# A change to a kernel

A Trainium2 kernel in Tile. Each change is traced through the code before it is run; then its result is given, and at the end why.

## The inputs

From the reference program:

~~~python
kernel_name = 'mk_adj_resnorm_d2_adj_512_70ba11'
def setup_inputs(seed: int = 0):
    np.random.seed(seed)
    _w = jnp.asarray
    def _rec_inputs():
        import jax
        import jax.numpy as jnp
        _gk = jax.random.key(seed)
        x = -0.0005207 + 1.001 * jax.random.normal(jax.random.fold_in(_gk, 1), (64, 256, 512), jnp.float32)
        _a = jax.random.bernoulli(jax.random.fold_in(_gk, 2), 0.0625, (64, 256, 256))
        _a = jnp.logical_or(_a, jnp.eye(256, dtype=bool))
        _af = _a.astype(jnp.float32)
        adj = _af
        _nm = jnp.ones((64, 256), dtype=bool)
        nodemask = _nm
        return x, adj, nodemask
    x, adj, nodemask = _rec_inputs()
    def _L0_gnn_setup():
        import jax, jax.numpy as jnp
        import numpy as np
        N = 4096
        F_IN = 512
        UNITS = 64
        HEADS = 8
        NEG_BIG = -10000000000.0
        key = jax.random.key(seed)
        ks = jax.random.split(key, 7)
        X = jax.random.normal(ks[0], (1, N, F_IN), dtype=jnp.float32)
        A = (jax.random.uniform(ks[1], (1, N, N)) < 0.008).astype(jnp.float32)
        A = jnp.maximum(A, jnp.eye(N, dtype=jnp.float32)[None])
        glorot = lambda k, shp: jax.random.uniform(k, shp, jnp.float32, -1.0, 1.0) * jnp.sqrt(6.0 / (shp[-2] + shp[-1]))
        W = glorot(ks[2], (HEADS, F_IN, UNITS))
        b = jnp.zeros((HEADS, UNITS), dtype=jnp.float32)
        a_self = glorot(ks[3], (HEADS, UNITS, 1))[..., 0]
        a_neigh = glorot(ks[4], (HEADS, UNITS, 1))[..., 0]
        return {'X': X, 'A': A, 'W': W, 'b': b, 'a_self': a_self, 'a_neigh': a_neigh}
    _L0_gnn_all = _L0_gnn_setup()
    _L0_gnn_in = {k: v for k, v in _L0_gnn_all.items() if k in ('W', 'b', 'a_self', 'a_neigh', )}
    del _L0_gnn_all
    def _L1_gnn_setup():
        import jax, jax.numpy as jnp
        import numpy as np
        HEADS = 8
        DIM_HEAD = 64
        LA = 0.33
        LD = 0.33
        LG = 0.33
        key = jax.random.key(seed)
        ks = jax.random.split(key, 6)
        B, N, D = (4, 1024, 512)
        inner = HEADS * DIM_HEAD
        x = jax.random.normal(ks[0], (B, N, D), jnp.float32)
        mask = jax.random.uniform(ks[1], (B, N)) < 0.9
        adjacency_mat = (jax.random.uniform(ks[2], (B, N, N)) < 0.05).astype(jnp.float32)
        distance_mat = jax.random.uniform(ks[3], (B, N, N), jnp.float32) * 5.0
        W_qkv = jax.random.normal(ks[4], (D, inner * 3), jnp.float32) * 0.02
        W_out = jax.random.normal(ks[5], (inner, D), jnp.float32) * 0.02
        b_out = jnp.zeros((D,), jnp.float32)
        return {'x': x, 'mask': mask, 'adjacency_mat': adjacency_mat, 'distance_mat': distance_mat, 'W_qkv': W_qkv, 'W_out': W_out, 'b_out': b_out}
    _L1_gnn_all = _L1_gnn_setup()
    _L1_gnn_in = {k: v for k, v in _L1_gnn_all.items() if k in ('W_qkv', 'W_out', 'b_out', )}
    del _L1_gnn_all
    return {
        "x": x,
        "adj": adj,
        "nodemask": nodemask,
        "L0_gnn_W": _L0_gnn_in["W"],
        "L0_gnn_b": _L0_gnn_in["b"],
        "L0_gnn_a_self": _L0_gnn_in["a_self"],
        "L0_gnn_a_neigh": _L0_gnn_in["a_neigh"],
        "L1_gnn_W_qkv": _L1_gnn_in["W_qkv"],
        "L1_gnn_W_out": _L1_gnn_in["W_out"],
        "L1_gnn_b_out": _L1_gnn_in["b_out"],
    }
~~~

## The kernel

This version passes the check below.

~~~python
from contextlib import ExitStack
import concourse.bass as bass
import concourse.tile as tile
from concourse import mybir
from concourse.masks import make_identity
from concourse._compat import with_exitstack
FT = mybir.dt.float32
U8 = mybir.dt.uint8
AF = mybir.ActivationFunctionType
ALU = mybir.AluOpType
AX = mybir.AxisListType
@with_exitstack
def kernel_body(
    ctx: ExitStack,
    tc: tile.TileContext,
    x: bass.AP,
    adj: bass.AP,
    nodemask: bass.AP,
    w0: bass.AP,
    b0: bass.AP,
    a_self: bass.AP,
    a_neigh: bass.AP,
    w_qkv: bass.AP,
    w_out: bass.AP,
    b_out: bass.AP,
    out: bass.AP,
):
    nc = tc.nc
    P = 128
    NB, N, F = x.shape
    H, _, U = w0.shape
    T = N // P
    C = F // P
    HG = H // 2
    UA = U + 1
    NEG = 1e10
    HIDE = 2.0**100
    TINY = 1e-30
    LA = 0.33
    L_BOTH = 0.33
    EPS = 1e-5
    consts = ctx.enter_context(tc.tile_pool(name="consts", bufs=1))
    io = ctx.enter_context(tc.tile_pool(name="io", bufs=3))
    work = ctx.enter_context(tc.tile_pool(name="work", bufs=2))
    small = ctx.enter_context(tc.tile_pool(name="small", bufs=4))
    dram = ctx.enter_context(
        tc.tile_pool(name="dram", bufs=3, space=bass.MemoryType.DRAM)
    )
    psum = ctx.enter_context(
        tc.tile_pool(name="psum", bufs=2, space=bass.MemoryType.PSUM)
    )
    def ps_tile(shape, name):
        return psum.tile(shape, FT, tag="mm", name=name, bufs=4)
    matmul = nc.tensor.matmul
    def transpose(dst, src):
        nc.tensor.transpose(dst, src, ident[: src.shape[0], : src.shape[0]])
    traced, last = set(), {}
    def in_order():
        new = []
        for ins in reversed(nc.cur_bb.bb.instructions):
            if ins.name in traced:
                break
            traced.add(ins.name)
            new.append(ins)
        for ins in reversed(new):
            if ins.engine == mybir.EngineType.SP:
                continue
            if ins.engine in last:
                tc.add_manual_dep(
                    ins,
                    last[ins.engine],
                    mybir.DependencyInfo(
                        mybir.DependencyClass.NoSync, mybir.DependencyReason.DATA
                    ),
                    reason="order of the source",
                )
            last[ins.engine] = ins.name
    X, ADJ, MROW = {}, {}, {}
    def load(b):
        X[b] = io.tile([P, T, F], FT, tag="x", name=f"x_{b}", bufs=3)
        nc.sync.dma_start(X[b], x[b].rearrange("(t p) f -> p t f", p=P))
        ADJ[b] = io.tile([P, T, N], FT, tag="adj", name=f"adj_{b}", bufs=3)
        nc.sync.dma_start(ADJ[b], adj[b].rearrange("(t p) n -> p t n", p=P))
        MROW[b] = io.tile([P, N], U8, tag="mask", name=f"mask_{b}", bufs=4)
        nc.sync.dma_start(MROW[b], nodemask[b].partition_broadcast(P))
    load(0)
    w0_sb = consts.tile([P, C, H, U], FT, name="w0_sb")
    for c in range(C):
        nc.sync.dma_start(
            w0_sb[:, c], w0[:, c * P : (c + 1) * P, :].rearrange("h p u -> p h u")
        )
    mask_sb = io.tile([NB, N], U8, tag="mask", name="mask_sb", bufs=4)
    nc.sync.dma_start(mask_sb, nodemask)
    b0_bc = consts.tile([P, F], FT, name="b0_bc")
    nc.scalar.dma_start(b0_bc, b0.rearrange("h u -> (h u)").partition_broadcast(P))
    bo_bc = consts.tile([P, F], FT, name="bo_bc")
    nc.scalar.dma_start(bo_bc, b_out.partition_broadcast(P))
    wqkv_sb = consts.tile([P, C, 3, H, U], FT, name="wqkv_sb")
    for c in range(C):
        for s in range(3):
            nc.scalar.dma_start(
                wqkv_sb[:, c, s],
                w_qkv[c * P : (c + 1) * P, :].rearrange(
                    "p (h s u) -> p s h u", s=3, u=U
                )[:, s],
            )
    wo_sb = consts.tile([P, C, F], FT, name="wo_sb")
    nc.scalar.dma_start(wo_sb, w_out.rearrange("(c p) f -> p c f", p=P))
    ident = consts.tile([P, P], FT, name="ident")
    make_identity(nc, ident)
    eps = consts.tile([P, 1], FT, name="eps")
    nc.vector.memset(eps, EPS)
    neg = consts.tile([P, 1], FT, name="neg")
    nc.vector.memset(neg, -NEG)
    ones = consts.tile([P, P // 4], FT, name="ones")
    nc.vector.memset(ones, 1.0 / LA)
    mhalf = consts.tile([P, T], FT, name="mhalf")
    nc.vector.memset(mhalf, -0.5)
    wa = consts.tile([P, C, 2, H], FT, name="wa")
    for s, a in enumerate((a_self, a_neigh)):
        a_bc = work.tile([P, H, U], FT, tag="oT", name=f"a_bc_{s}", bufs=1)
        nc.sync.dma_start(
            a_bc.rearrange("p h u -> p (h u)"),
            a.rearrange("h u -> (h u)").partition_broadcast(P),
        )
        for c in range(C):
            prod = work.tile([P, H, U], FT, tag="o", name=f"prod_{c}_{s}", bufs=1)
            nc.vector.tensor_mul(prod, w0_sb[:, c], a_bc)
            nc.vector.tensor_reduce(wa[:, c, s], prod, AX.X, ALU.add)
    for c in range(C):
        nc.vector.tensor_scalar_mul(wqkv_sb[:, c, 0], wqkv_sb[:, c, 0], U**-0.5)
    maskf = work.tile([NB, N], FT, tag="far", name="maskf", bufs=1)
    nc.vector.tensor_copy(maskf, mask_sb)
    pm = ps_tile([P, T, NB], "pm")
    for t in range(T):
        transpose(pm[:, t, :], maskf[:, t * P : (t + 1) * P])
    hide = consts.tile([P, T, NB], FT, name="hide")
    nc.vector.tensor_scalar(hide, pm, -1.0, HIDE, op0=ALU.add, op1=ALU.mult)
    m33 = consts.tile([P, T, NB], FT, name="m33")
    nc.vector.tensor_scalar_mul(m33, pm, L_BOTH)
    def transposed(src, dst, b, what):
        def one(t):
            pt = ps_tile([P, C, P], f"pt_{what}_{b}_{t}")
            for c in range(C):
                transpose(pt[:, c, :], src[:, t, c * P : (c + 1) * P])
            nc.scalar.copy(dst[:, :, t * P : (t + 1) * P], pt)
        return one
    def weighted(g, t, weights, v, b, what):
        av = ps_tile([P, HG, UA], f"av_{what}_{b}_{g}_{t}")
        for k in range(HG):
            h = g * HG + k
            for j in range(T):
                matmul(
                    av[:, k, :],
                    weights[h][:, j, t * P : (t + 1) * P],
                    v[:, j, h, :],
                    start=(j == 0),
                    stop=(j == T - 1),
                )
        return av
    def layernorm(dst, src, b, what):
        mv = small.tile([P, T, 2], FT, tag="mv", name=f"mv_{what}_{b}")
        for t in range(T):
            st = small.tile([P, 6], FT, tag="st", name=f"st_{what}_{b}_{t}")
            nc.vector.bn_stats(st, src[:, t, :])
            nc.vector.bn_aggr(mv[:, t, :], st)
        rstd = small.tile([P, T], FT, tag="rstd", name=f"rstd_{what}_{b}")
        nc.gpsimd.tensor_scalar_add(rstd, mv[:, :, 1], EPS)
        nc.gpsimd.tensor_tensor(rstd, rstd, mhalf, op=ALU.pow)
        shift = small.tile([P, T], FT, tag="shift", name=f"shift_{what}_{b}")
        nc.vector.scalar_tensor_tensor(
            shift, mv[:, :, 0], -1.0, rstd, op0=ALU.mult, op1=ALU.mult
        )
        for t in range(T):
            nc.scalar.activation(
                dst[:, t, :],
                src[:, t, :],
                AF.Identity,
                bias=shift[:, t : t + 1],
                scale=rstd[:, t : t + 1],
            )
    V0, GB, CCOL, AT, CT, MF = {}, {}, {}, {}, {}, {}
    def proj0(b):
        xT = work.tile([P, C, N], FT, tag="xT", name=f"xT_{b}")
        feat = work.tile([P, T, H, U], FT, tag="feat", name=f"feat_{b}", bufs=1)
        V0[b] = work.tile([P, T, H, UA], FT, tag="v0", name=f"v0_{b}")
        GB[b] = work.tile([P, H, N + 1], FT, tag="gb", name=f"gb_{b}", bufs=1)
        AT[b] = work.tile([P, T, N], FT, tag="at", name=f"at_{b}")
        CT[b] = work.tile([P, T, N], FT, tag="ct", name=f"ct_{b}", bufs=4)
        ecol = small.tile([P, T, 2, H], FT, tag="ecol", name=f"ecol_{b}", bufs=2)
        CCOL[b] = small.tile([P, T, H], FT, tag="ccol", name=f"ccol_{b}", bufs=2)
        wcol = small.tile([P, T, H], FT, tag="wcol", name=f"wcol_{b}", bufs=2)
        tr = transposed(X[b], xT, b, "x")
        def adjacency():
            pa = ps_tile([P, T, N], f"pa_{b}")
            for j in range(T):
                for t in range(T):
                    transpose(
                        pa[:, j, t * P : (t + 1) * P],
                        ADJ[b][:, t, j * P : (j + 1) * P],
                    )
            far = work.tile([P, T, N], FT, tag="far", name=f"far_{b}", bufs=1)
            nc.scalar.activation(far, pa, AF.Exp, scale=-1.0)
            nc.scalar.activation(AT[b], pa, AF.Exp, bias=neg, scale=NEG)
            nc.vector.tensor_add(CT[b], pa, far)
            mrow = MF[b] = small.tile([P, N], FT, tag="mf", name=f"mf_{b}", bufs=3)
            nc.gpsimd.tensor_copy(mrow, MROW[b])
            for j in range(T):
                nc.vector.scalar_tensor_tensor(
                    CT[b][:, j, :],
                    CT[b][:, j, :],
                    m33[:, j, b : b + 1],
                    mrow,
                    op0=ALU.mult,
                    op1=ALU.mult,
                )
            even = work.tile([P, N], FT, tag="far", name=f"even_{b}", bufs=1)
            nc.gpsimd.tensor_scalar(
                even, mrow, -LA / N, LA / N, op0=ALU.mult, op1=ALU.add
            )
            for j in range(T):
                nc.gpsimd.tensor_add(CT[b][:, j, :], CT[b][:, j, :], even)
        def logits():
            pe = ps_tile([P, T, 2 * H], f"pe_{b}")
            for t in range(T):
                for c in range(C):
                    matmul(
                        pe[:, t, :],
                        xT[:, c, t * P : (t + 1) * P],
                        wa[:, c].rearrange("p s h -> p (s h)"),
                        start=(c == 0),
                        stop=(c == C - 1),
                    )
            nc.vector.tensor_copy(ecol.rearrange("p t s h -> p t (s h)"), pe)
        def rows():
            pr = ps_tile([H, 2, N], f"pr_{b}")
            for s in range(2):
                for t in range(T):
                    transpose(pr[:, s, t * P : (t + 1) * P], ecol[:, t, s, :])
            grow = small.tile([H, N + 1], FT, tag="grow", name=f"grow_{b}", bufs=2)
            nb = small.tile([H, 1], FT, tag="nb", name=f"nb_{b}", bufs=2)
            nc.vector.tensor_reduce(grow[:, N : N + 1], pr[:, 1, :], AX.X, ALU.max)
            nc.vector.tensor_scalar_mul(nb, grow[:, N : N + 1], -0.8)
            nc.scalar.activation(
                grow[:, :N], pr[:, 0, :], AF.Exp, bias=nb, scale=-0.8
            )
            nc.vector.tensor_scalar(
                grow[:, :N], grow[:, :N], 1.0, TINY, op0=ALU.min, op1=ALU.max
            )
            gs = dram.tile([H, N + 1], FT, tag="gs", name=f"gs_{b}")
            nc.sync.dma_start(gs, grow)
            nc.sync.dma_start(
                GB[b].rearrange("p h n -> p (h n)"),
                gs.rearrange("h n -> (h n)").partition_broadcast(P),
            )
        def columns():
            nd = small.tile([P, T, H], FT, tag="nd", name=f"nd_{b}", bufs=2)
            nc.vector.tensor_sub(
                nd,
                ecol[:, :, 1, :],
                GB[b][:, :, N].unsqueeze(1).to_broadcast([P, T, H]),
            )
            nc.scalar.activation(CCOL[b], nd, AF.Exp, scale=0.8)
            nc.scalar.activation(wcol, nd, AF.Exp, scale=0.2)
        def features(t):
            pf = ps_tile([P, F], f"pf_{b}_{t}")
            for c in range(C):
                matmul(
                    pf,
                    xT[:, c, t * P : (t + 1) * P],
                    w0_sb[:, c].rearrange("p h u -> p (h u)"),
                    start=(c == 0),
                    stop=(c == C - 1),
                )
            nc.scalar.copy(feat[:, t].rearrange("p h u -> p (h u)"), pf)
        def scaled(t):
            nc.gpsimd.tensor_mul(
                V0[b][:, t, :, :U],
                feat[:, t],
                wcol[:, t, :].unsqueeze(2).to_broadcast([P, H, U]),
            )
            nc.gpsimd.tensor_copy(V0[b][:, t, :, U], wcol[:, t, :])
        return dict(
            xT=tr,
            logits=logits,
            rows=rows,
            columns=columns,
            adjacency=adjacency,
            features=features,
            scaled=scaled,
        )
    X1 = {}
    def attend0(b):
        o = work.tile([P, T, F], FT, tag="o", name=f"o0_{b}", bufs=1)
        X1[b] = io.tile([P, T, F], FT, tag="x1", name=f"x1_{b}", bufs=3)
        pT = {}
        def weights(h):
            pT[h] = work.tile([P, T, N], FT, tag="pT", name=f"pT_{b}_{h}", bufs=8)
            for j in range(T):
                nc.vector.scalar_tensor_tensor(
                    pT[h][:, j, :],
                    GB[b][:, h, :N],
                    CCOL[b][:, j, h : h + 1],
                    AT[b][:, j, :],
                    op0=ALU.max,
                    op1=ALU.mult,
                )
        def values(g, t):
            av = weighted(g, t, pT, V0[b], b, "h0")
            rec = small.tile([P, HG], FT, tag="rec", name=f"rec0_{b}_{g}_{t}")
            nc.vector.reciprocal(rec, av[:, :, U])
            s = slice(g * HG * U, (g + 1) * HG * U)
            nc.vector.tensor_mul(
                o[:, t, s].rearrange("p (h u) -> p h u", u=U),
                av[:, :, :U],
                rec.unsqueeze(2).to_broadcast([P, HG, U]),
            )
            nc.gpsimd.tensor_add(o[:, t, s], o[:, t, s], b0_bc[:, s])
        def end():
            for t in range(T):
                nc.vector.scalar_tensor_tensor(
                    o[:, t, :], o[:, t, :], 0.0, X[b][:, t, :], op0=ALU.max, op1=ALU.add
                )
            layernorm(X1[b], o, b, "l0")
            X.pop(b)
        return dict(weights=weights, values=values, end=end)
    QK, V1 = {}, {}
    def proj1(b):
        hT = work.tile([P, C, N], FT, tag="xT", name=f"hT_{b}")
        QK[b] = work.tile([P, HG, 2, N], FT, tag="qk", name=f"qk_{b}", bufs=1)
        V1[b] = work.tile([P, T, H, U], FT, tag="v1", name=f"v1_{b}")
        tr = transposed(X1[b], hT, b, "h")
        def qk(g):
            pq = ps_tile([P, 2, N], f"pq_{b}_{g}")
            for s in range(2):
                for c in range(C):
                    matmul(
                        pq[:, s, :],
                        wqkv_sb[:, c, s, 2 * g : 2 * g + 2, :].rearrange(
                            "p h u -> p (h u)"
                        ),
                        hT[:, c, :],
                        start=(c == 0),
                        stop=(c == C - 1),
                    )
            nc.scalar.copy(QK[b][:, g], pq)
        def values(t):
            pv = ps_tile([P, F], f"pv_{b}_{t}")
            for c in range(C):
                matmul(
                    pv,
                    hT[:, c, t * P : (t + 1) * P],
                    wqkv_sb[:, c, 2].rearrange("p h u -> p (h u)"),
                    start=(c == 0),
                    stop=(c == C - 1),
                )
            nc.scalar.copy(V1[b][:, t].rearrange("p h u -> p (h u)"), pv)
        return dict(hT=tr, qk=qk, values=values)
    PROBS, REC = {}, {}
    def softmax1(b):
        PROBS[b] = [
            work.tile([P, 2, T, N], FT, tag="p", name=f"p_{b}_{g}", bufs=6)
            for g in range(HG)
        ]
        REC[b] = work.tile([P, 4, 2, N], FT, tag="rb", name=f"rb_{b}", bufs=1)
        both = {}
        def scores(g):
            pz = psum.tile([P, 2, T, N], FT, tag="sc", name=f"pz_{b}_{g}", bufs=2)
            for j in range(T):
                for r in range(2):
                    rows = slice(r * U, (r + 1) * U)
                    matmul(
                        pz[:, r, j, :],
                        QK[b][rows, g, 1, j * P : (j + 1) * P],
                        QK[b][rows, g, 0, :],
                        start=True,
                        stop=True,
                    )
            p = PROBS[b][g]
            for j in range(T):
                nc.scalar.activation(
                    p[:, :, j, :], pz[:, :, j, :], AF.Exp, bias=hide[:, j, b : b + 1]
                )
            both[g] = work.tile([P, 2, N], FT, tag="both", name=f"both_{b}_{g}", bufs=3)
            nc.vector.scalar_tensor_tensor(
                both[g], p[:, :, 0, :], TINY, p[:, :, 1, :], op0=ALU.add, op1=ALU.add
            )
        def sums(pd, g):
            for r in range(2):
                k = 2 * (g % 2) + r
                matmul(
                    pd[k * 32 : (k + 1) * 32, g // 2, :],
                    ones,
                    both[g][:, r, :],
                    start=True,
                    stop=True,
                    tile_position=(0, 32 * k),
                )
        def reciprocals():
            pd = ps_tile([P, 2, N], f"pd_{b}")
            for g in range(HG):
                sums(pd, g)
            rec = work.tile([P, 2, N], FT, tag="rec1", name=f"rec1_{b}", bufs=1)
            nc.vector.reciprocal(rec, pd)
            nc.vector.tensor_mul(
                rec, rec, MF[b].unsqueeze(1).to_broadcast([P, 2, N])
            )
            rs = dram.tile([4, 2, N], FT, tag="rs", name=f"rs_{b}")
            nc.sync.dma_start(rs, rec[0:P:32])
            nc.sync.dma_start(
                REC[b].rearrange("p k g n -> p (k g n)"),
                rs.rearrange("k g n -> (k g n)").partition_broadcast(P),
            )
        return dict(scores=scores, reciprocals=reciprocals)
    def attend1(b):
        oT = work.tile([P, C, N], FT, tag="oT", name=f"oT_{b}", bufs=1)
        av = {}
        def weights(g):
            p = PROBS[b][g]
            for r in range(2):
                k = 2 * (g % 2) + r
                nc.gpsimd.tensor_mul(
                    p[:, r],
                    p[:, r],
                    REC[b][:, k, g // 2, :].unsqueeze(1).to_broadcast([P, T, N]),
                )
                nc.vector.tensor_add(p[:, r], p[:, r], CT[b])
        def values(g):
            if g % 2 == 0:
                av[0] = ps_tile([P, 2, N], f"av1_{b}_{g}")
            for j in range(T):
                for r in range(2):
                    matmul(
                        av[0][r * U : (r + 1) * U, g % 2, :],
                        V1[b][:, j, 2 * g + r, :],
                        PROBS[b][g][:, r, j, :],
                        start=(j == 0),
                        stop=(j == T - 1),
                    )
            if g % 2 == 1:
                nc.scalar.copy(oT[:, g - 1 : g + 1, :], av[0])
        def residual():
            for t in range(T):
                nc.gpsimd.tensor_add(X1[b][:, t, :], X1[b][:, t, :], bo_bc)
        def project(t):
            po = ps_tile([P, F], f"po_{b}_{t}")
            for c in range(C):
                matmul(
                    po,
                    oT[:, c, t * P : (t + 1) * P],
                    wo_sb[:, c, :],
                    start=(c == 0),
                    stop=(c == C - 1),
                )
            nc.vector.tensor_add(X1[b][:, t, :], po, X1[b][:, t, :])
        def end():
            layernorm(X1[b], X1[b], b, "l1")
            nc.sync.dma_start(out[b].rearrange("(t p) f -> p t f", p=P), X1[b])
        return dict(
            weights=weights, residual=residual, values=values, project=project, end=end
        )
    stages = dict(
        proj0=proj0, attend0=attend0, proj1=proj1, softmax1=softmax1, attend1=attend1
    )
    S = {}
    def do(stage, b, step, *args):
        if 0 <= b < NB:
            if (stage, b) not in S:
                S[stage, b] = stages[stage](b)
            S[stage, b][step](*args)
            in_order()
    def attention0_beside_projections1(b):
        do("proj1", b - 1, "qk", 0)
        do("attend0", b, "weights", 4)
        do("attend0", b, "weights", 5)
        do("attend1", b - 2, "weights", 0)
        do("proj1", b - 1, "qk", 1)
        do("attend0", b, "weights", 6)
        do("attend0", b, "weights", 7)
        do("attend0", b, "values", 0, 0)
        do("attend1", b - 2, "weights", 1)
        do("proj1", b - 1, "qk", 2)
        do("attend0", b, "values", 0, 1)
        do("attend1", b - 2, "weights", 2)
        do("proj1", b - 1, "qk", 3)
        do("attend0", b, "values", 1, 0)
        do("attend1", b - 2, "weights", 3)
        do("proj1", b - 1, "values", 0)
        do("attend0", b, "values", 1, 1)
        do("proj0", b + 1, "xT", 0)
        do("proj0", b + 1, "xT", 1)
        do("attend0", b, "end")
        do("attend1", b - 2, "residual")
        do("proj1", b - 1, "values", 1)
    def attention1_beside_projections0(b):
        for g in range(HG):
            do("attend1", b - 2, "values", g)
        do("softmax1", b - 1, "scores", 0)
        do("softmax1", b - 1, "scores", 1)
        do("proj0", b + 1, "logits")
        do("proj0", b + 1, "features", 0)
        do("softmax1", b - 1, "scores", 2)
        do("softmax1", b - 1, "scores", 3)
        do("proj0", b + 1, "rows")
        do("attend1", b - 2, "project", 0)
        do("proj0", b + 1, "adjacency")
        do("softmax1", b - 1, "reciprocals")
        do("proj0", b + 1, "features", 1)
        do("proj1", b, "hT", 0)
        do("proj1", b, "hT", 1)
        do("proj0", b + 1, "columns")
        for t in range(T):
            do("proj0", b + 1, "scaled", t)
        do("attend1", b - 2, "project", 1)
        do("attend1", b - 2, "end")
        for h in range(HG):
            do("attend0", b + 1, "weights", h)
    if NB > 1:
        load(1)
    for b in range(-1, NB + 2):
        if 0 <= b and b + 2 < NB:
            load(b + 2)
        attention0_beside_projections1(b)
        attention1_beside_projections0(b)
_INS = [
    "x",
    "adj",
    "nodemask",
    "L0_gnn_W",
    "L0_gnn_b",
    "L0_gnn_a_self",
    "L0_gnn_a_neigh",
    "L1_gnn_W_qkv",
    "L1_gnn_W_out",
    "L1_gnn_b_out",
]
def kernel(**inputs):
    import numpy as _np
    import concourse.bacc as _bacc
    import concourse.tile as _tile
    from concourse import mybir as _mybir
    from concourse.bass_utils import run_bass_kernel_spmd as _run
    nc = _bacc.Bacc("TRN2", target_bir_lowering=False, num_devices=1)
    arrays, args = {}, []
    for name in _INS:
        a = _np.ascontiguousarray(inputs[name])
        if a.dtype == _np.bool_:
            a = a.view(_np.uint8)
        arrays[f"in_{name}_dram"] = a
        args.append(
            nc.dram_tensor(
                f"in_{name}_dram",
                a.shape,
                _mybir.dt.from_np(a.dtype),
                kind="ExternalInput",
            ).ap()
        )
    args.append(
        nc.dram_tensor(
            "out_0_dram", inputs["x"].shape, _mybir.dt.float32, kind="ExternalOutput"
        ).ap()
    )
    with _tile.TileContext(nc) as tc:
        kernel_body(tc, *args)
    r = _run(nc, [arrays], core_ids=[0])
    return r.results[0]["out_0_dram"]
~~~

## The check

Each version is built for the chip and then run in the instruction-level simulator with its race detector on. The run must end, and the outputs must be finite and agree with the reference within bounds. A version can fail by a data race, a semaphore race, a deadlock, NaN or inf, wrong values, a read of memory that it has not written, or a refusal by the build. The simulator fills memory that was never written with NaN and refuses most reads of bytes that still belong to an earlier tile. Tile gives a tile its slot at its first write; tiles of one tag take their slots in the order in which the code first writes them, while other ready work may be reordered; a deadlock over slots is found when the kernel is built.

## Change 1, to the kernel above

~~~diff
--- before.py
+++ after.py
@@ -85,27 +85,46 @@
         nc.sync.dma_start(MROW[b], nodemask[b].partition_broadcast(P))
     load(0)
     w0_sb = consts.tile([P, C, H, U], FT, name="w0_sb")
+    a_bc = [
+        work.tile([P, H, U], FT, tag=tag, name=f"a_bc_{tag}", bufs=bufs)
+        for tag, bufs in (("oT", 1), ("p", 7))
+    ]
+    mask_sb = io.tile([NB, N], U8, tag="mask", name="mask_sb", bufs=4)
     for c in range(C):
         nc.sync.dma_start(
             w0_sb[:, c], w0[:, c * P : (c + 1) * P, :].rearrange("h p u -> p h u")
         )
-    mask_sb = io.tile([NB, N], U8, tag="mask", name="mask_sb", bufs=4)
-    nc.sync.dma_start(mask_sb, nodemask)
+        if c == 0:
+            nc.sync.dma_start(mask_sb, nodemask)
+            for a, dst in zip((a_self, a_neigh), a_bc):
+                nc.sync.dma_start(
+                    dst.rearrange("p h u -> p (h u)"),
+                    a.rearrange("h u -> (h u)").partition_broadcast(P),
+                )
     b0_bc = consts.tile([P, F], FT, name="b0_bc")
-    nc.scalar.dma_start(b0_bc, b0.rearrange("h u -> (h u)").partition_broadcast(P))
-    bo_bc = consts.tile([P, F], FT, name="bo_bc")
-    nc.scalar.dma_start(bo_bc, b_out.partition_broadcast(P))
+    nc.sync.dma_start(b0_bc, b0.rearrange("h u -> (h u)").partition_broadcast(P))
+    if NB > 1:
+        load(1)
     wqkv_sb = consts.tile([P, C, 3, H, U], FT, name="wqkv_sb")
-    for c in range(C):
-        for s in range(3):
-            nc.scalar.dma_start(
+    for s in range(3):
+        for c in range(C):
+            nc.sync.dma_start(
                 wqkv_sb[:, c, s],
                 w_qkv[c * P : (c + 1) * P, :].rearrange(
                     "p (h s u) -> p s h u", s=3, u=U
                 )[:, s],
             )
+    KG = P // (N // 16)
+    rowmask = consts.tile([P, NB, 16], U8, name="rowmask")
+    for k in range(KG):
+        nc.sync.dma_start(
+            rowmask[k * P // KG : (k + 1) * P // KG],
+            nodemask.rearrange("b (n c) -> n b c", c=16),
+        )
+    bo_bc = consts.tile([P, F], FT, name="bo_bc")
+    nc.sync.dma_start(bo_bc, b_out.partition_broadcast(P))
     wo_sb = consts.tile([P, C, F], FT, name="wo_sb")
-    nc.scalar.dma_start(wo_sb, w_out.rearrange("(c p) f -> p c f", p=P))
+    nc.sync.dma_start(wo_sb, w_out.rearrange("(c p) f -> p c f", p=P))
     ident = consts.tile([P, P], FT, name="ident")
     make_identity(nc, ident)
     eps = consts.tile([P, 1], FT, name="eps")
@@ -116,19 +135,6 @@
     nc.vector.memset(ones, 1.0 / LA)
     mhalf = consts.tile([P, T], FT, name="mhalf")
     nc.vector.memset(mhalf, -0.5)
-    wa = consts.tile([P, C, 2, H], FT, name="wa")
-    for s, a in enumerate((a_self, a_neigh)):
-        a_bc = work.tile([P, H, U], FT, tag="oT", name=f"a_bc_{s}", bufs=1)
-        nc.sync.dma_start(
-            a_bc.rearrange("p h u -> p (h u)"),
-            a.rearrange("h u -> (h u)").partition_broadcast(P),
-        )
-        for c in range(C):
-            prod = work.tile([P, H, U], FT, tag="o", name=f"prod_{c}_{s}", bufs=1)
-            nc.vector.tensor_mul(prod, w0_sb[:, c], a_bc)
-            nc.vector.tensor_reduce(wa[:, c, s], prod, AX.X, ALU.add)
-    for c in range(C):
-        nc.vector.tensor_scalar_mul(wqkv_sb[:, c, 0], wqkv_sb[:, c, 0], U**-0.5)
     maskf = work.tile([NB, N], FT, tag="far", name="maskf", bufs=1)
     nc.vector.tensor_copy(maskf, mask_sb)
     pm = ps_tile([P, T, NB], "pm")
@@ -138,6 +144,15 @@
     nc.vector.tensor_scalar(hide, pm, -1.0, HIDE, op0=ALU.add, op1=ALU.mult)
     m33 = consts.tile([P, T, NB], FT, name="m33")
     nc.vector.tensor_scalar_mul(m33, pm, L_BOTH)
+    wa = consts.tile([P, C, 2, H], FT, name="wa")
+    for c in range(C):
+        for s in range(2):
+            prod = work.tile([P, H, U], FT, tag="o", name=f"prod_{c}_{s}", bufs=1)
+            nc.vector.tensor_mul(prod, w0_sb[:, c], a_bc[s])
+            nc.vector.tensor_reduce(wa[:, c, s], prod, AX.X, ALU.add)
+    def scale_q():
+        for c in range(C):
+            nc.vector.tensor_scalar_mul(wqkv_sb[:, c, 0], wqkv_sb[:, c, 0], U**-0.5)
     def transposed(src, dst, b, what):
         def one(t):
             pt = ps_tile([P, C, P], f"pt_{what}_{b}_{t}")
@@ -179,19 +194,19 @@
                 bias=shift[:, t : t + 1],
                 scale=rstd[:, t : t + 1],
             )
-    V0, GB, CCOL, AT, CT, MF = {}, {}, {}, {}, {}, {}
+    V0, GB, CCOL, AT, CT = {}, {}, {}, {}, {}
     def proj0(b):
         xT = work.tile([P, C, N], FT, tag="xT", name=f"xT_{b}")
         feat = work.tile([P, T, H, U], FT, tag="feat", name=f"feat_{b}", bufs=1)
         V0[b] = work.tile([P, T, H, UA], FT, tag="v0", name=f"v0_{b}")
         GB[b] = work.tile([P, H, N + 1], FT, tag="gb", name=f"gb_{b}", bufs=1)
-        AT[b] = work.tile([P, T, N], FT, tag="at", name=f"at_{b}")
-        CT[b] = work.tile([P, T, N], FT, tag="ct", name=f"ct_{b}", bufs=4)
         ecol = small.tile([P, T, 2, H], FT, tag="ecol", name=f"ecol_{b}", bufs=2)
         CCOL[b] = small.tile([P, T, H], FT, tag="ccol", name=f"ccol_{b}", bufs=2)
         wcol = small.tile([P, T, H], FT, tag="wcol", name=f"wcol_{b}", bufs=2)
         tr = transposed(X[b], xT, b, "x")
         def adjacency():
+            AT[b] = work.tile([P, T, N], FT, tag="at", name=f"at_{b}", bufs=1)
+            CT[b] = work.tile([P, T, N], FT, tag="ct", name=f"ct_{b}", bufs=3)
             pa = ps_tile([P, T, N], f"pa_{b}")
             for j in range(T):
                 for t in range(T):
@@ -203,7 +218,7 @@
             nc.scalar.activation(far, pa, AF.Exp, scale=-1.0)
             nc.scalar.activation(AT[b], pa, AF.Exp, bias=neg, scale=NEG)
             nc.vector.tensor_add(CT[b], pa, far)
-            mrow = MF[b] = small.tile([P, N], FT, tag="mf", name=f"mf_{b}", bufs=3)
+            mrow = small.tile([P, N], FT, tag="mf", name=f"mf_{b}", bufs=1)
             nc.gpsimd.tensor_copy(mrow, MROW[b])
             for j in range(T):
                 nc.vector.scalar_tensor_tensor(
@@ -237,7 +252,7 @@
             for s in range(2):
                 for t in range(T):
                     transpose(pr[:, s, t * P : (t + 1) * P], ecol[:, t, s, :])
-            grow = small.tile([H, N + 1], FT, tag="grow", name=f"grow_{b}", bufs=2)
+            grow = small.tile([H, N + 1], FT, tag="grow", name=f"grow_{b}", bufs=1)
             nb = small.tile([H, 1], FT, tag="nb", name=f"nb_{b}", bufs=2)
             nc.vector.tensor_reduce(grow[:, N : N + 1], pr[:, 1, :], AX.X, ALU.max)
             nc.vector.tensor_scalar_mul(nb, grow[:, N : N + 1], -0.8)
@@ -272,7 +287,7 @@
                     start=(c == 0),
                     stop=(c == C - 1),
                 )
-            nc.scalar.copy(feat[:, t].rearrange("p h u -> p (h u)"), pf)
+            nc.vector.tensor_add(feat[:, t].rearrange("p h u -> p (h u)"), pf, b0_bc)
         def scaled(t):
             nc.gpsimd.tensor_mul(
                 V0[b][:, t, :, :U],
@@ -315,7 +330,6 @@
                 av[:, :, :U],
                 rec.unsqueeze(2).to_broadcast([P, HG, U]),
             )
-            nc.gpsimd.tensor_add(o[:, t, s], o[:, t, s], b0_bc[:, s])
         def end():
             for t in range(T):
                 nc.vector.scalar_tensor_tensor(
@@ -359,10 +373,9 @@
     PROBS, REC = {}, {}
     def softmax1(b):
         PROBS[b] = [
-            work.tile([P, 2, T, N], FT, tag="p", name=f"p_{b}_{g}", bufs=6)
+            work.tile([P, 2, T, N], FT, tag="p", name=f"p_{b}_{g}", bufs=7)
             for g in range(HG)
         ]
-        REC[b] = work.tile([P, 4, 2, N], FT, tag="rb", name=f"rb_{b}", bufs=1)
         both = {}
         def scores(g):
             pz = psum.tile([P, 2, T, N], FT, tag="sc", name=f"pz_{b}_{g}", bufs=2)
@@ -381,7 +394,7 @@
                 nc.scalar.activation(
                     p[:, :, j, :], pz[:, :, j, :], AF.Exp, bias=hide[:, j, b : b + 1]
                 )
-            both[g] = work.tile([P, 2, N], FT, tag="both", name=f"both_{b}_{g}", bufs=3)
+            both[g] = work.tile([P, 2, N], FT, tag="both", name=f"both_{b}_{g}", bufs=4)
             nc.vector.scalar_tensor_tensor(
                 both[g], p[:, :, 0, :], TINY, p[:, :, 1, :], op0=ALU.add, op1=ALU.add
             )
@@ -396,35 +409,46 @@
                     stop=True,
                     tile_position=(0, 32 * k),
                 )
-        def reciprocals():
+        REC1 = {}
+        def row_sums():
             pd = ps_tile([P, 2, N], f"pd_{b}")
             for g in range(HG):
                 sums(pd, g)
-            rec = work.tile([P, 2, N], FT, tag="rec1", name=f"rec1_{b}", bufs=1)
-            nc.vector.reciprocal(rec, pd)
-            nc.vector.tensor_mul(
-                rec, rec, MF[b].unsqueeze(1).to_broadcast([P, 2, N])
-            )
+            den = work.tile([P, 2, N], FT, tag="den", name=f"den_{b}", bufs=1)
+            nc.scalar.copy(den, pd)
+            ds = dram.tile([4, 2, N], FT, tag="ds", name=f"ds_{b}")
+            nc.sync.dma_start(ds, den[0:P:32])
+            rec = REC1[0] = small.tile(
+                [P, 16], FT, tag="rec1", name=f"rec1_{b}", bufs=2
+            )
+            nc.sync.dma_start(rec, ds.rearrange("k g (m c) -> (k g m) c", c=16))
+        def invert():
+            rec = REC1[0]
+            nc.vector.reciprocal(rec, rec)
+            nc.vector.tensor_mul(rec, rec, rowmask[:, b])
+            REC[b] = work.tile([P, 4, 2, N], FT, tag="rb", name=f"rb_{b}", bufs=1)
             rs = dram.tile([4, 2, N], FT, tag="rs", name=f"rs_{b}")
-            nc.sync.dma_start(rs, rec[0:P:32])
+            nc.sync.dma_start(rs.rearrange("k g (m c) -> (k g m) c", c=16), rec)
             nc.sync.dma_start(
                 REC[b].rearrange("p k g n -> p (k g n)"),
                 rs.rearrange("k g n -> (k g n)").partition_broadcast(P),
             )
-        return dict(scores=scores, reciprocals=reciprocals)
+        return dict(scores=scores, sums=row_sums, invert=invert)
     def attend1(b):
         oT = work.tile([P, C, N], FT, tag="oT", name=f"oT_{b}", bufs=1)
         av = {}
         def weights(g):
-            p = PROBS[b][g]
-            for r in range(2):
-                k = 2 * (g % 2) + r
-                nc.gpsimd.tensor_mul(
-                    p[:, r],
-                    p[:, r],
-                    REC[b][:, k, g // 2, :].unsqueeze(1).to_broadcast([P, T, N]),
-                )
-                nc.vector.tensor_add(p[:, r], p[:, r], CT[b])
+            p, k = PROBS[b][g], 2 * (g % 2)
+            nc.vector.tensor_mul(
+                p,
+                p,
+                REC[b][:, k : k + 2, g // 2, :]
+                .unsqueeze(2)
+                .to_broadcast([P, 2, T, N]),
+            )
+            nc.vector.tensor_add(
+                p, p, CT[b].unsqueeze(1).to_broadcast([P, 2, T, N])
+            )
         def values(g):
             if g % 2 == 0:
                 av[0] = ps_tile([P, 2, N], f"av1_{b}_{g}")
@@ -469,27 +493,41 @@
                 S[stage, b] = stages[stage](b)
             S[stage, b][step](*args)
             in_order()
+    def start():
+        do("proj0", 0, "xT", 0)
+        do("proj0", 0, "xT", 1)
+        do("proj0", 0, "features", 0)
+        do("proj0", 0, "features", 1)
+        do("proj0", 0, "logits")
+        do("proj0", 0, "rows")
+        do("proj0", 0, "adjacency")
+        do("proj0", 0, "columns")
+        for t in range(T):
+            do("proj0", 0, "scaled", t)
+        for h in range(HG):
+            do("attend0", 0, "weights", h)
     def attention0_beside_projections1(b):
         do("proj1", b - 1, "qk", 0)
         do("attend0", b, "weights", 4)
         do("attend0", b, "weights", 5)
-        do("attend1", b - 2, "weights", 0)
         do("proj1", b - 1, "qk", 1)
         do("attend0", b, "weights", 6)
         do("attend0", b, "weights", 7)
         do("attend0", b, "values", 0, 0)
-        do("attend1", b - 2, "weights", 1)
+        do("softmax1", b - 2, "invert")
+        do("attend1", b - 2, "weights", 0)
         do("proj1", b - 1, "qk", 2)
         do("attend0", b, "values", 0, 1)
-        do("attend1", b - 2, "weights", 2)
+        do("attend1", b - 2, "weights", 1)
         do("proj1", b - 1, "qk", 3)
         do("attend0", b, "values", 1, 0)
-        do("attend1", b - 2, "weights", 3)
+        do("attend1", b - 2, "weights", 2)
         do("proj1", b - 1, "values", 0)
         do("attend0", b, "values", 1, 1)
         do("proj0", b + 1, "xT", 0)
         do("proj0", b + 1, "xT", 1)
         do("attend0", b, "end")
+        do("attend1", b - 2, "weights", 3)
         do("attend1", b - 2, "residual")
         do("proj1", b - 1, "values", 1)
     def attention1_beside_projections0(b):
@@ -504,8 +542,8 @@
         do("proj0", b + 1, "rows")
         do("attend1", b - 2, "project", 0)
         do("proj0", b + 1, "adjacency")
-        do("softmax1", b - 1, "reciprocals")
         do("proj0", b + 1, "features", 1)
+        do("softmax1", b - 1, "sums")
         do("proj1", b, "hT", 0)
         do("proj1", b, "hT", 1)
         do("proj0", b + 1, "columns")
@@ -515,13 +553,48 @@
         do("attend1", b - 2, "end")
         for h in range(HG):
             do("attend0", b + 1, "weights", h)
-    if NB > 1:
-        load(1)
-    for b in range(-1, NB + 2):
-        if 0 <= b and b + 2 < NB:
+    def end():
+        b = NB - 1
+        do("proj1", b, "qk", 0)
+        do("proj1", b, "qk", 1)
+        do("softmax1", b - 1, "invert")
+        do("softmax1", b, "scores", 0)
+        do("softmax1", b, "scores", 1)
+        do("attend1", b - 1, "weights", 0)
+        do("attend1", b - 1, "weights", 1)
+        do("proj1", b, "qk", 2)
+        do("proj1", b, "qk", 3)
+        do("softmax1", b, "scores", 2)
+        do("attend1", b - 1, "weights", 2)
+        do("attend1", b - 1, "weights", 3)
+        do("proj1", b, "values", 0)
+        do("attend1", b - 1, "residual")
+        do("attend1", b, "residual")
+        for g in range(HG):
+            do("attend1", b - 1, "values", g)
+        do("softmax1", b, "scores", 3)
+        do("proj1", b, "values", 1)
+        do("softmax1", b, "sums")
+        do("softmax1", b, "invert")
+        do("attend1", b, "weights", 0)
+        do("attend1", b - 1, "project", 0)
+        do("attend1", b - 1, "project", 1)
+        for g in range(HG):
+            if g > 0:
+                do("attend1", b, "weights", g)
+            do("attend1", b, "values", g)
+        do("attend1", b - 1, "end")
+        do("attend1", b, "project", 0)
+        do("attend1", b, "project", 1)
+        do("attend1", b, "end")
+    start()
+    scale_q()
+    for b in range(NB):
+        if b + 2 < NB:
             load(b + 2)
         attention0_beside_projections1(b)
         attention1_beside_projections0(b)
+    end()
 _INS = [
     "x",
     "adj",
~~~

### Trace

1. Hunks in order.
 - Setup: `a_bc` becomes two tiles, in tag "oT" (bufs 1) and tag "p" (bufs 7). The `mask_sb` DMA and both `a_bc` DMAs follow w0 chunk 0. The scalar DMAs move to `nc.sync`, `load(1)` comes earlier, and `rowmask` [128, 64, 16] U8 is new.
 - `wa` moves after `m33`. The q scaling becomes `scale_q()`.
 - `MF` goes. `AT` (bufs 2 to 1) and `CT` (4 to 3) are now made inside `adjacency`. `mf` goes 3 to 1, `grow` 2 to 1.
 - `features` evacuates with a vector add of `b0_bc`. The gpsimd add in `attend0` goes.
 - "p" goes 6 to 7, "both" 3 to 4. `reciprocals` splits into `sums` (den, ds, rec1) and `invert` (rs, REC).
 - `attend1.weights` does one multiply and one add over [P,2,T,N], both on vector.
 - The schedule gains `start()` and `end()`; the loop is now range(NB).

2. Space, in bytes per partition.
 - consts: 8192+2048+2048+24576+8192+512+32+32+128+32+256+512+512+1024 = 48096.
 - io: 12288+6144+1024+12288 = 31744.
 - work: far 2048, xT 8192, feat 4096, v0 8320, gb 8224, at 2048, ct 6144, oT 4096, o 4096, pT 16384, qk 8192, v1 8192, p 28672, rb 8192, both 8192, den 2048 = 127136.
 - small: about 3552.
 - Total 210528 against about 208 KiB. By the same sum the earlier version holds 210432, so growth is 96 bytes. It fits. PSUM is unchanged: mm 4 banks, sc 2×2 banks.

3. Does moving the bias change the values? V0 = wcol·(feat+b0), with wcol itself in column U. Dividing by the sum of weights gives the old value plus b0, the same algebra. `tensor_add(feat, pf, b0_bc)` has one PSUM input, and vector may take one. `b0_bc` is written by its DMA earlier in the code. The values hold.

4. `sums`: each k = 0..3 writes 32 partitions of pd and g//2 covers both columns, so all of [128,2,256] is written before `nc.scalar.copy(den, pd)`. `den[0:P:32]` takes partitions 0, 32, 64, 96, giving ds[k,g,n]. The view "(k g m) c" has 4·2·16 = 128 rows of 16, matching rec [P,16]; ds is contiguous, so the merge is legal.

5. Does `rowmask` line up? Row q = (k,g,m) has m = q mod 16. KG = 128/16 = 8, and copy k fills partitions 16k..16k+15 with nodemask[b, 16m+c]. All 128 partitions get written, and `rowmask[:, b]` is [128,16]. It is U8 times fp32 on vector; the VectorE page of the Trainium skill says computation is fp32 internally with integer operands converted, so the value 1 is exact. Whether the builder takes two input dtypes is not printed; nothing shown refuses it.

6. `invert` writes rs through the inverse view, and REC reads it flat as (k g n). REC[b][:, k, g//2] with k = 2·(g%2)+r matches the slice `k : k + 2` for r = 0, 1. The broadcast has three free dims, (2, step 512), (T, step 0), (N, step 1); the "three 3-D patterns" of tensor_tensor hold it. CT broadcasts over r and needs no more dims. In-place output addresses equal the input addresses exactly. Legal.

7. Tags cut to one slot, middle trip b = 10.
 - `at`: AT[11] is written in `adjacency` of attention1(10); AT[10] is last read in `weights` 7 of attention0(10), earlier in vector order. Closed.
 - `ct`, 3 slots: CT[11] needs CT[8]'s slot; CT[8] is last read by attend1(8) `weights` 3 in attention0(10), before. Live are 9, 10, 11.
 - `mf` and `grow` live within one step plus one DMA, and no later code reads them, since the `MF` use is removed.
 - `rb`: REC[8] is written in attention0(10); REC[7] was last read in attention0(9).
 - `den`: the copy in attention1(11) waits only for the ds DMA of attention1(10).

8. Is REC read before it exists? `sums`(9) runs in attention1(10), `invert`(9) in attention0(11), and the next line is attend1(9) `weights` 0. `REC[b]` is looked up at that call. CT[b] and AT[b] are likewise looked up inside functions called after `adjacency`. At b = 0 and 1 the `0 <= b` guard skips negative batches; softmax1(0) starts in attention1(1), after QK[0] from attention0(1).

9. Start. `a_bc_p` is the first writer of tag "p", released after the `wa` products; p_0_0 comes much later. `a_bc_oT` is likewise read only in setup. Tag "mask": MROW0, mask_sb, MROW1, MROW2 fill four slots; MROW3 needs one of them released, and MROW0 is read in adjacency(0) within `start()`. Tag "x": X3 at b = 1 needs X0, whose last read is attend0(0) `end`. `scale_q()` runs once, before qk of batch 0 at b = 1, and Tile orders the read after the write. Batch 0 runs every proj0 step and weights 0..3; attention0(0) supplies 4..7.

10. Tag "xT", two slots: xT_0, xT_1, hT_0, xT_2, hT_1. hT_0 takes xT_0's slot after features(0) and logits(0). xT_2, in attention0(1), takes xT_1's slot, whose last reader is features(1,1) in attention1(0). hT_1, in attention1(1), takes hT_0's slot, last read by `values` 1 at the close of attention0(1). No circle.

11. mm slots in attention1: the order is av1, av1, pe, pf0, pr, po0, pa, pf1, pd, pt, pt, po1. The newly moved pf1 is read by vector, after `adjacency` in vector order and independent of pd. With "both" at 4, the writes of both[g] wait only for the previous batch's sums. No cycle.

12. End, b = 63. p_62_0..3 hold four slots; p_63_0, 1, 2 take the other three. p_63_3 comes after attend1(62) `values` 0..3, so p_62_0's slot can free. QK[63] at qk 0 needs QK[62], read by scores(62) in attention1(63). qk 0,1 precede scores 0,1; qk 2,3 precede scores 2 and 3. V1[62] and V1[63] use the two v1 slots. oT_63 is first written after both projects of 62. REC[63] is written after `weights` 3 of 62.

13. Does the early attend1(63) `residual` spoil X1[63]? Its hT transposes are traced in attention1(63), before, so the gpsimd add waits for those reads. `project` 63 adds onto X1 later. Batch 61 is finished and stored in attention1(63), batches 62 and 63 in `end()`, so every output row is written.

14. DRAM: ds and rs are Tile tiles, written in full before being read; Tile orders the view accesses. SP is left out of `in_order`, but its DMAs wait for their data and slots on work already traced.

15. Weighing: no fault found in slots, shapes, values or order. The riskiest new access is `nc.vector.tensor_mul(rec, rec, rowmask[:, b])`, closed by the eight `rowmask[k * P // KG : ...]` DMAs; next is the eighth "p" tile in `end()`, closed by attend1(62) `values` standing before scores 3. The forecast is a pass, the remaining doubt being a builder check that is not printed.

Verdict before the run: it passes the check (chance of passing: 88 in 100).

### Result

The version passed the check. It also gave the right result on a Trainium2 chip.

## Why change 1 passed

A near version deadlocked:

~~~text
DeadlockException: Deadlock detected!
Tile x_6_1492 (needed by I-1493, InstDMACopy from kernel.py::81) is waiting for a slot of tag 'x' of pool 'io' (bufs=3); all of that tag's slots are held by x_3_463, x_4_764, x_5_1128.
Tile mask_8_2224 (needed by I-2225, InstDMACopy from kernel.py::85) is waiting for a slot of tag 'mask' of pool 'io' (bufs=4); all of that tag's slots are held by mask_4_768, mask_5_1132, mask_6_1496, mask_7_1860.
Tile both_1_3_1010 (needed by I-1011, InstTensorScalarPtr from kernel.py::399) is waiting for a slot of tag 'both' of pool 'work' (bufs=3); all of that tag's slots are held by both_1_0_967, both_1_1_976, both_1_2_1001.
[cut]
~~~

From that version to this one (the hunks that bear on the fault; 9 others are left out):

~~~diff
--- before.py
+++ after.py
@@ -396,5 +395,5 @@
                     p[:, :, j, :], pz[:, :, j, :], AF.Exp, bias=hide[:, j, b : b + 1]
                 )
-            both[g] = work.tile([P, 2, N], FT, tag="both", name=f"both_{b}_{g}", bufs=3)
+            both[g] = work.tile([P, 2, N], FT, tag="both", name=f"both_{b}_{g}", bufs=4)
             nc.vector.scalar_tensor_tensor(
                 both[g], p[:, :, 0, :], TINY, p[:, :, 1, :], op0=ALU.add, op1=ALU.add
~~~

Vector writes `both[3]` at the close of `scores` 3. With three slots that write needs `both[0]` released by `sums(pd, 0)`.

TensorE reaches it only after the `rows`, `project`, `adjacency` and `features` 1 work. `in_order` pins each engine but SP, and `pd` needs a slot of tag "mm" (4). The tiles just before it, `pr`, `po`, `pa` and `pf` of `features` 1, all wait for Vector work traced after `both[3]`. That closes a circle.

`bufs=4` on tag "both" breaks it: the fourth tile has its own slot, and a later batch waits only for earlier sums.

The near version had `bufs=3`. Its message names `both_1_3` waiting while `both_1_0` to `both_1_2` hold the slots. Batch 0 escapes because no `project` runs there, so `pd` takes the slot of `pf` 0, which Vector empties earlier. The `x_6` and `mask_8` waits are likely downstream; the message is cut.

The first kernel also had three. There `reciprocals` stood before `features` 1, and `pf` 0 left by `nc.scalar.copy`, so `pd` took a slot freed without the stuck Vector queue. The slot rule comes from the check's text, the order from the code.

The trace in hindsight. The forecast was right. Step 11 decided it: "With "both" at 4, the writes of both[g] wait only for the previous batch's sums" is the true closing line. It did not follow the circle that three slots make, through `pd` and the four "mm" tiles that Vector must empty, so the margin was closed without being measured. The total of 210528 bytes and the growth of 96 recount correctly. The result settles the doubt of step 5 about a U8 operand beside fp32, and step 15's doubt about an unprinted builder check; both rested on builder behaviour that is not printed.

To carry over. When a reordering puts another PSUM tile ahead of the step that frees a tag, under pinned engine order, count that tag's tiles per batch and check which engine must empty each PSUM slot the freeing step needs.
